# Two-layer compressed interaction network over gathered embeddings with a top MLP

A Trainium2 kernel in raw Bass, and a series of changes to it. Each change is traced through the code, then its result is given.

The batch of 1024 is handled in 64 blocks of 16 rows; gpsimd gathers embedding rows, and sync writes them to `fields_dram` and reloads them as repeated copies in `xrep` and rotated copies in `rot_low` and `rot_high`. For each block, vector fills a ring of five `prod` buffers with two L0 products and eight L1 products, and tensor multiplies them by `w0_sb` and `w1` weights into `out0` and `out1`. Scalar rounds six of the L1 products into `zh`, gpsimd and vector form the remainders `zl`, and scalar also applies the relus and writes the hidden half into `hrep` for the next layer. Vector sums the relus over the embedding dimension into `feat0` and `feat1`, which a three-layer MLP turns into `y`. Every order between engines is a counting semaphore, such as `prod_made`, `prod_used`, `hrep_made` and `split_rounded`, whose counts are computed from the block number.

## The inputs

The reference program's inputs, by name, type and shape:

~~~text
dense_ctx: float32 [1024, 16]
ids: int32 [1024, 32]
tbl_0: float32 [125000, 64]
tbl_1: float32 [125000, 64]
tbl_2: float32 [125000, 64]
tbl_3: float32 [1250, 64]
tbl_4: float32 [1000, 64]
tbl_5: float32 [1000, 64]
tbl_6: float32 [12500, 64]
tbl_7: float32 [12500, 64]
tbl_8: float32 [1000, 64]
tbl_9: float32 [12500, 64]
tbl_10: float32 [1000, 64]
tbl_11: float32 [1250, 64]
tbl_12: float32 [12500, 64]
tbl_13: float32 [1250, 64]
tbl_14: float32 [1000, 64]
tbl_15: float32 [1250, 64]
tbl_16: float32 [1000, 64]
tbl_17: float32 [12500, 64]
tbl_18: float32 [12500, 64]
tbl_19: float32 [12500, 64]
tbl_20: float32 [12500, 64]
tbl_21: float32 [1250, 64]
tbl_22: float32 [1000, 64]
tbl_23: float32 [1000, 64]
tbl_24: float32 [1250, 64]
tbl_25: float32 [1000, 64]
tbl_26: float32 [1250, 64]
tbl_27: float32 [1000, 64]
tbl_28: float32 [1250, 64]
tbl_29: float32 [1250, 64]
tbl_30: float32 [1000, 64]
tbl_31: float32 [1000, 64]
W_top1: float32 [208, 512]
b_top1: float32 [512]
W_top2: float32 [512, 256]
b_top2: float32 [256]
W_top3: float32 [256, 1]
L0_rec_W0: float32 [128, 1024]
L0_rec_b0: float32 [128]
L0_rec_W1: float32 [128, 2048]
L0_rec_b1: float32 [128]
~~~

## The kernel

This version passes the check below.

~~~python
import numpy as np
import concourse.bass as bass
from concourse import mybir
from contextlib import ExitStack
F32 = mybir.dt.float32
I32 = mybir.dt.int32
ALU = mybir.AluOpType
ACT = mybir.ActivationFunctionType
AX = mybir.AxisListType
P = 128
BATCH, FIELDS, DIM, DENSE = 1024, 32, 64, 16
OUT = 128
HID = OUT // 2
QUADS = P // FIELDS
ROWS = 16
COLS = ROWS * DIM
BLOCKS = BATCH // ROWS
BANK = 512
HALVES = COLS // BANK
ROTS = FIELDS // QUADS
L0_FULL = ROTS // 2
LOW = ROTS // 2
LEFT = FIELDS // 2
HBLKS = HID // FIELDS
PAIR = 2
HALF = ROTS // PAIR
L0_STEPS = LOW // PAIR
L1_STEPS = HBLKS * HALF
HREP_OPS = P // HID + QUADS
STEPS = L0_STEPS + L1_STEPS
RING = 5
SPLIT = (0, 1, 2, 4, 5, 6)
POOL_SPLIT = (1, 2, 4, 5, 6)
DVE_SPLIT = 0
PARTS = 3
NS, NPS = len(SPLIT), len(POOL_SPLIT)
L1_ORDER = (0, 1, 2, 3, 7, 4, 5, 6)
F32R = mybir.dt.float32r
GROUP = 4
GROUPS = FIELDS // GROUP
AHEAD = 3
TILES = BATCH // P
TILE_BLOCKS = P // ROWS
assert GROUPS == TILE_BLOCKS and HBLKS == HALVES == PAIR
PITCH = BATCH * DIM + 1024
H1, H2 = 512, 256
C1, C2 = H1 // P, H2 // P
MN = BATCH // BANK
def l0_base(n):
    return L0_STEPS + (n - 1) * STEPS
def l1_base(n):
    return n * STEPS + 2 * L0_STEPS
def l1_used(n, k):
    return l1_base(n) + L1_ORDER.index(k) + 1
def is_past(n, m):
    return not isinstance(n, int) or n > m
def is_first(n):
    return not is_past(n, 0)
LAST = BLOCKS - 1
LAST_BASE = l1_base(LAST) - L0_STEPS
L1_SLOT = [l1_base(b) % RING for b in range(2)]
assert 2 * STEPS % RING == 0
def cin_mlp(nc, ids, dense_t, w0_first, w0_second, w0l_first, w0l_second, w1, b0, b1, w_top1, b_top1, w_top2, b_top2, w_top3,
            tables, y):
    ctx = ExitStack()
    with ctx:
        def sb(name, shape, dt=F32):
            return ctx.enter_context(nc.sbuf_tensor(name, shape, dt))
        def pb(name, shape):
            return ctx.enter_context(nc.psum_tensor(name, shape, F32))
        def sem(name):
            return ctx.enter_context(nc.semaphore(name))
        fields_dram = nc.dram_tensor("fields_dram", (2 * FIELDS, PITCH), F32).ap()
        idx_first = sb("idx_first", [P, FIELDS], I32)
        idx = [sb(f"idx{g}", [P, GROUP], I32) for g in range(GROUPS)]
        emb = sb("emb", [P, FIELDS, DIM])
        rot_low = [sb(f"rot_low{b}", [P, LOW, COLS]) for b in range(2)]
        rot_high = sb("rot_high", [P, ROTS - LOW, COLS])
        xrep = sb("xrep", [P, COLS])
        prod = [sb(f"prod{r}", [P, PAIR, COLS]) for r in range(RING)]
        relu = sb("relu", [P, 2, COLS])
        relu0, relu1 = relu[:, 0, :], relu[:, 1, :]
        zh = [sb(f"zh{u}", [P, PAIR, COLS], F32R) for u in range(PARTS)]
        zl = [sb(f"zl{u}", [P, PAIR, COLS], F32R) for u in range(PARTS)]
        left_x = sb("left_x", [P, BANK])
        left_y = sb("left_y", [P, BANK])
        left_z = sb("left_z", [P, BANK])
        left_parts = sb("left_parts", [P, BANK], F32R)
        w0_sb = sb("w0_sb", [P, LOW, OUT])
        w0b_sb = sb("w0b_sb", [P, LOW, OUT])
        w0l_sb = sb("w0l_sb", [P, HALVES, OUT])
        w0lb_sb = sb("w0lb_sb", [P, HALVES, OUT])
        w0l_parts = sb("w0l_parts", [P, HALVES, OUT], F32R)
        w1h = sb("w1h", [P, NS * PAIR, OUT], F32R)
        w1l = sb("w1l", [P, NS * PAIR, OUT], F32R)
        w1_sb = sb("w1_sb", [P, L1_STEPS * PAIR, OUT])
        b0_sb = sb("b0_sb", [P, 1])
        b1_sb = sb("b1_sb", [P, 1])
        wt1_sb = sb("wt1_sb", [P, 2, H1])
        bt1_sb = sb("bt1_sb", [P, C1])
        wt2_sb = sb("wt2_sb", [P, C1, H2])
        bt2_sb = sb("bt2_sb", [P, C2])
        wt3_sb = sb("wt3_sb", [P, C2])
        feat0 = sb("feat0", [P, BATCH])
        feat1 = sb("feat1", [P, BATCH])
        h1_sb = [prod[c // PAIR][:, c % PAIR, :] for c in range(C1)]
        h2_sb = relu
        y_sb = prod[C1 // PAIR][0:1, 0, :]
        out0 = pb("out0", [P, COLS])
        out1 = pb("out1", [P, COLS])
        hrep = pb("hrep", [P, HBLKS, COLS])
        banks = [hrep[:, j // HALVES, (j % HALVES) * BANK:(j % HALVES + 1) * BANK] for j in range(4)] + \
                [out0[:, j * BANK:(j + 1) * BANK] for j in range(2)] + \
                [out1[:, j * BANK:(j + 1) * BANK] for j in range(2)]
        idx_first_loaded = sem("idx_first_loaded")
        idx_loaded = [sem(f"idx_loaded{g}") for g in range(GROUPS)]
        group_started = sem("group_started")
        gathered = [sem(f"gathered{g}") for g in range(GROUPS)]
        scratch_written = [sem(f"scratch_written{g}") for g in range(GROUPS)]
        xrep_loaded = sem("xrep_loaded")
        left_loaded = sem("left_loaded")
        rot_low_loaded = [[sem(f"rot_low_loaded{b}_{t}") for t in range(L0_STEPS)] for b in range(2)]
        rot_high_loaded = [sem(f"rot_high_loaded{t}") for t in range(L0_STEPS, HALF)]
        w0_loaded = sem("w0_loaded")
        w1_loaded = sem("w1_loaded")
        bias_loaded = sem("bias_loaded")
        top_loaded = sem("top_loaded")
        w0_folded = sem("w0_folded")
        w0l_rounded = sem("w0l_rounded")
        w0l_split = sem("w0l_split")
        w1_rounded = sem("w1_rounded")
        w1_split = sem("w1_split")
        zeroed = sem("zeroed")
        prod_made = sem("prod_made")
        prod_used = sem("prod_used")
        split_rounded = sem("split_rounded")
        pool_split_made = sem("pool_split_made")
        dve_split_made = sem("dve_split_made")
        left_made = sem("left_made")
        left_rounded = sem("left_rounded")
        left_split = sem("left_split")
        left_used = sem("left_used")
        relu0_made = sem("relu0_made")
        relu1_made = sem("relu1_made")
        hrep_made = sem("hrep_made")
        sum0_made = sem("sum0_made")
        sum1_made = sem("sum1_made")
        h1_done = sem("h1_done")
        h1_made = sem("h1_made")
        h2_done = sem("h2_done")
        h2_made = sem("h2_made")
        y_done = sem("y_done")
        y_made = sem("y_made")
        y_stored = sem("y_stored")
        block = ctx.enter_context(nc.Block())
        def split_made(n, k):
            if k == DVE_SPLIT:
                return dve_split_made, n + 1
            return pool_split_made, n * NPS + (POOL_SPLIT.index(k) + 1)
        def over_tiles(eng, period, end):
            full = TILES - 2
            with eng.Fori(0, full) as i:
                for v in range(TILE_BLOCKS):
                    period(i * TILE_BLOCKS + v, v, i + (1 + (v + AHEAD) // GROUPS))
            start = full * TILE_BLOCKS
            tail = start + TILE_BLOCKS - 1
            for n in range(start, tail):
                v = n % TILE_BLOCKS
                period(n, v, TILES - 1 if v + AHEAD < GROUPS else None)
            pairs = (end - tail) // 2
            with eng.Fori(0, pairs) as i:
                for u in range(2):
                    period(i * 2 + (tail + u), TILE_BLOCKS - 1 + u, None)
            for n in range(tail + 2 * pairs, end):
                period(n, n % TILE_BLOCKS, None)
        @block.gpsimd
        def _(pool):
            def gather(f, src, c):
                pool.indirect_dma_start(
                    out=emb[:, f, :], out_offset=None, in_=tables[f],
                    in_offset=bass.IndirectOffsetOnAxis(ap=src[:, c:c + 1], axis=0),
                ).then_inc(gathered[f // GROUP], 16)
            def load_idx(g, tile):
                pool.dma_start(idx[g][:, :], ids[bass.ds(tile * P, P), g * GROUP:(g + 1) * GROUP]
                               ).then_inc(idx_loaded[g], 16)
            def gather_group(g, tile):
                pool.wait_ge(idx_loaded[g], tile * 16)
                pool.sem_inc(group_started, 1)
                for c in range(GROUP):
                    gather(g * GROUP + c, idx[g], c)
            def split(n, k, slot):
                u = SPLIT.index(k)
                pool.wait_ge(split_rounded, n * NS + (u + 1))
                pool.tensor_tensor(zl[u % PARTS][:, :, :], prod[(slot + k) % RING][:, :, :],
                                   zh[u % PARTS][:, :, :].bitcast(F32), ALU.subtract).then_inc(pool_split_made, 1)
            def period(n, v, tile):
                slot = L1_SLOT[v % 2]
                for k in POOL_SPLIT:
                    split(n, k, slot)
                if tile is not None:
                    g = (v + AHEAD) % GROUPS
                    gather_group(g, tile)
                    if not (isinstance(tile, int) and g == GROUPS - 1):
                        after, tile_after = (g + 1) % GROUPS, tile + (g + 1) // GROUPS
                        pool.wait_ge(scratch_written[after], tile_after * 32)
                        load_idx(after, tile_after)
            pool.wait_ge(idx_first_loaded, 16)
            for f in range(FIELDS):
                gather(f, idx_first, f)
            for g in range(AHEAD + 1):
                load_idx(g, 1)
            for g in range(AHEAD):
                pool.wait_ge(scratch_written[g], 32)
                gather_group(g, 1)
            pool.wait_ge(scratch_written[AHEAD], 32)
            over_tiles(pool, period, LAST)
            for k in POOL_SPLIT:
                split(LAST, k, LAST_BASE)
        @block.sync
        def _(sp):
            def write_scratch(t, g):
                sp.wait_ge(gathered[g], (t + 1) * (16 * GROUP))
                for c in range(2):
                    row = c * FIELDS + g * GROUP
                    sp.dma_start(
                        fields_dram[row:row + GROUP, bass.ds(t * (P * DIM), P * DIM)].rearrange(
                            "f (p d) -> p f d", d=DIM),
                        emb[:, g * GROUP:(g + 1) * GROUP, :]).then_inc(scratch_written[g], 16)
            def scratch_ready(n):
                for g in range(GROUPS):
                    sp.wait_ge(scratch_written[g], n * (32 // TILE_BLOCKS) + 32)
            def load_rotations(n, t, tile, loaded):
                for q in range(QUADS):
                    row = t * PAIR * QUADS + q
                    rows = fields_dram[row:row + FIELDS, bass.ds(n * COLS, COLS)]
                    both = bass.AP(tensor=rows.tensor, offset=rows.offset,
                                   ap=[[PITCH, FIELDS], [QUADS * PITCH, PAIR], [1, COLS]])
                    sp.dma_start(tile[q * FIELDS:(q + 1) * FIELDS, :, :], both).then_inc(loaded, 16)
            def load_l0(n, b, new_tile=False):
                cols = bass.ds(n * COLS, COLS)
                if new_tile:
                    scratch_ready(n)
                if not is_first(n):
                    sp.wait_ge(prod_made, l0_base(n - 1) + L0_STEPS if is_past(n, 1) else L0_STEPS)
                for q in range(QUADS):
                    sp.dma_start(xrep[q * FIELDS:(q + 1) * FIELDS, :], fields_dram[0:FIELDS, cols]
                                 ).then_inc(xrep_loaded, 16)
                for t in range(L0_STEPS):
                    if is_past(n, 1):
                        sp.wait_ge(prod_made, l1_base(n - 2) + (HALF + t + 1))
                    load_rotations(n, t, rot_low[b][:, t * PAIR:(t + 1) * PAIR, :], rot_low_loaded[b][t])
                if not is_first(n):
                    sp.wait_ge(left_made, n)
                for tile, row in ((left_x, 0), (left_y, LEFT)):
                    for q in range(QUADS):
                        sp.dma_start(tile[q * FIELDS:(q + 1) * FIELDS, :],
                                     fields_dram[row:row + LEFT, cols].rearrange("i (h c) -> h i c", h=HALVES)
                                     ).then_inc(left_loaded, 16)
            def load_high(n):
                for t in range(L0_STEPS, HALF):
                    if not is_first(n):
                        sp.wait_ge(prod_made, l1_base(n - 1) + (HALF + t + 1))
                    at = (t - L0_STEPS) * PAIR
                    load_rotations(n, t, rot_high[:, at:at + PAIR, :], rot_high_loaded[t - L0_STEPS])
            def period(n, v, tile):
                load_l0(n + 2, v % 2, new_tile=v == TILE_BLOCKS - 2)
                load_high(n + 1)
                if tile is not None:
                    write_scratch(tile, (v + AHEAD) % GROUPS)
            sp.dma_start(idx_first[:, :], ids[0:P, :]).then_inc(idx_first_loaded, 16)
            for g in range(GROUPS):
                write_scratch(0, g)
            for n in range(2):
                load_l0(n, n, new_tile=n == 0)
            load_high(0)
            for g in range(AHEAD):
                write_scratch(1, g)
            over_tiles(sp, period, LAST - 1)
            load_high(LAST)
            sp.wait_ge(y_made, MN)
            sp.dma_start(y.rearrange("b o -> o b"), y_sb[0:1, :]).then_inc(y_stored, 16)
            sp.wait_ge(y_stored, 16)
        @block.scalar
        def _(act):
            act.dma_start(w0_sb[:, :, :], w0_first).then_inc(w0_loaded, 16)
            act.dma_start(w0b_sb[:, :, :], w0_second).then_inc(w0_loaded, 16)
            act.dma_start(w0l_sb[:, :, :], w0l_first).then_inc(w0_loaded, 16)
            act.dma_start(w0lb_sb[:, :, :], w0l_second).then_inc(w0_loaded, 16)
            act.dma_start(b0_sb[:, :], b0).then_inc(bias_loaded, 16)
            act.dma_start(b1_sb[:, :], b1).then_inc(bias_loaded, 16)
            act.dma_start(w1_sb[:, :, :], w1).then_inc(w1_loaded, 16)
            act.wait_ge(zeroed, 1)
            act.dma_start(feat0[0:DENSE, :], dense_t).then_inc(top_loaded, 16)
            act.dma_start(wt1_sb[:, :, :], w_top1).then_inc(top_loaded, 16)
            act.dma_start(bt1_sb[:, :], b_top1).then_inc(top_loaded, 16)
            act.dma_start(wt2_sb[:, :, :], w_top2).then_inc(top_loaded, 16)
            act.dma_start(bt2_sb[:, :], b_top2).then_inc(top_loaded, 16)
            act.dma_start(wt3_sb[:, :], w_top3).then_inc(top_loaded, 16)
            def finish_l0(n):
                act.wait_ge(left_used, n + 1)
                if not is_first(n):
                    act.wait_ge(sum0_made, n)
                act.activation(relu0[HID:P, :], out0[HID:P, :], ACT.Relu,
                               bias=b0_sb[HID:P, :]).then_inc(relu0_made, 1)
            def replicate_h(n, j):
                if j == 0:
                    act.wait_ge(left_used, n + 1)
                if not is_first(n):
                    act.wait_ge(prod_made, l1_base(n - 1) + (j + 1) * HALF)
                rows = HID if j == 0 else FIELDS
                for c in range(P // rows):
                    to = slice(c * rows, (c + 1) * rows)
                    h = slice(0, HID) if j == 0 else slice((c + j) % HBLKS * FIELDS, ((c + j) % HBLKS + 1) * FIELDS)
                    act.activation(hrep[to, j, :], out0[h, :], ACT.Relu, bias=b0_sb[h, :]).then_inc(hrep_made, 1)
            def finish_l1(n, base=None):
                base = l1_base(n) if base is None else base
                act.wait_ge(prod_used, base + L1_STEPS)
                if not is_first(n):
                    act.wait_ge(sum1_made, n)
                act.activation(relu1[:, :], out1[:, :], ACT.Relu, bias=b1_sb[:, :]).then_inc(relu1_made, 1)
            def round_left(n):
                act.wait_ge(left_made, n + 1)
                if not is_first(n):
                    act.wait_ge(left_used, n)
                act.activation(left_parts[:, :], left_z[:, :], ACT.Copy).then_inc(left_rounded, 1)
            def round_split(n, k, slot, base=None):
                base = l1_base(n) if base is None else base
                u = SPLIT.index(k)
                act.wait_ge(prod_made, base + (k + 1))
                if u >= PARTS:
                    act.wait_ge(prod_used, base + (L1_ORDER.index(SPLIT[u - PARTS]) + 1))
                elif not is_first(n):
                    before = max(w for w in range(NS) if w % PARTS == u)
                    act.wait_ge(prod_used, l1_used(n - 1, SPLIT[before]))
                act.activation(zh[u % PARTS][:, :, :], prod[(slot + k) % RING][:, :, :],
                               ACT.Copy).then_inc(split_rounded, 1)
            def period(n, b):
                slot = L1_SLOT[b]
                round_left(n + 1)
                for u in range(2):
                    round_split(n, SPLIT[u], slot)
                if not is_first(n):
                    finish_l1(n - 1)
                round_split(n, SPLIT[2], slot)
                finish_l0(n + 1)
                replicate_h(n + 1, 0)
                for u in range(3, NS):
                    round_split(n, SPLIT[u], slot)
                replicate_h(n + 1, 1)
            act.wait_ge(w0_folded, 4)
            act.activation(w0l_parts[:, :, :], w0l_sb[:, :, :], ACT.Copy).then_inc(w0l_rounded, 1)
            act.wait_ge(w1_loaded, 16)
            for u in range(NS):
                act.activation(w1h[:, u * PAIR:(u + 1) * PAIR, :],
                               w1_sb[:, SPLIT[u] * PAIR:(SPLIT[u] + 1) * PAIR, :], ACT.Copy).then_inc(w1_rounded, 1)
            act.wait_ge(bias_loaded, 32)
            round_left(0)
            finish_l0(0)
            replicate_h(0, 0)
            replicate_h(0, 1)
            for n in range(3):
                period(n, n % 2)
            with act.Fori(1, BLOCKS // 2 - 1) as i:
                period(i * 2 + 1, 1)
                period(i * 2 + 2, 0)
            finish_l1(LAST - 1)
            for u in range(NS):
                round_split(LAST, SPLIT[u], LAST_BASE, LAST_BASE)
            finish_l1(LAST, LAST_BASE)
            act.wait_ge(top_loaded, 96)
            for j in range(C1 * MN):
                c, half = j // MN, j % MN
                act.wait_ge(h1_done, j + 1)
                act.activation(h1_sb[c][:, half * BANK:(half + 1) * BANK], banks[j], ACT.Relu,
                               bias=bt1_sb[:, c:c + 1]).then_inc(h1_made, 1)
            for j in range(C2 * MN):
                c, half = j // MN, j % MN
                act.wait_ge(h2_done, j + 1)
                act.activation(h2_sb[:, c, half * BANK:(half + 1) * BANK], banks[j], ACT.Relu,
                               bias=bt2_sb[:, c:c + 1]).then_inc(h2_made, 1)
            for half in range(MN):
                act.wait_ge(y_done, half + 1)
                act.activation(y_sb[0:1, half * BANK:(half + 1) * BANK], banks[C2 * MN + half][0:1, :],
                               ACT.Copy).then_inc(y_made, 1)
        @block.vector
        def _(dve):
            nc.vector.memset(feat0[:, :], 0.0).then_inc(zeroed, 1)
            dve.wait_ge(w0_loaded, 64)
            for rows, k in ((slice(FIELDS, HID), slice(0, 1)), (slice(HID, P), slice(0, 1)), (slice(0, P), slice(1, LOW))):
                nc.vector.tensor_tensor(w0_sb[rows, k, :], w0_sb[rows, k, :], w0b_sb[rows, k, :],
                                        ALU.add).then_inc(w0_folded, 1)
            nc.vector.tensor_tensor(w0l_sb[:, :, :], w0l_sb[:, :, :], w0lb_sb[:, :, :], ALU.add).then_inc(w0_folded, 1)
            dve.wait_ge(w0l_rounded, 1)
            for q in (1, 3):
                rows = slice(q * FIELDS, (q + 1) * FIELDS)
                nc.vector.tensor_tensor(w0l_parts[rows, :, :], w0l_sb[rows, :, :],
                                        w0l_parts[rows, :, :].bitcast(F32), ALU.subtract).then_inc(w0l_split, 1)
            for u in range(NS):
                dve.wait_ge(w1_rounded, u + 1)
                nc.vector.tensor_tensor(w1l[:, u * PAIR:(u + 1) * PAIR, :],
                                        w1_sb[:, SPLIT[u] * PAIR:(SPLIT[u] + 1) * PAIR, :],
                                        w1h[:, u * PAIR:(u + 1) * PAIR, :].bitcast(F32),
                                        ALU.subtract).then_inc(w1_split, 1)
            def twice(ap):
                return ap.unsqueeze(1).broadcast_to([P, PAIR, COLS])
            def product(slot, in0, in1):
                nc.vector.tensor_tensor(prod[slot % RING][:, :, :], in0, in1, ALU.mult).then_inc(prod_made, 1)
            def wait_l1_freed(n, k):
                if k in SPLIT:
                    dve.wait_ge(*split_made(n, k))
                else:
                    dve.wait_ge(prod_used, l1_used(n, k))
            def products_l0(n, b, slot, nth, before=None):
                dve.wait_ge(xrep_loaded, (n + 1) * (16 * QUADS))
                for t in range(L0_STEPS):
                    dve.wait_ge(rot_low_loaded[b][t], nth * (16 * QUADS))
                    if before is not None:
                        wait_l1_freed(before, L1_STEPS - RING + t)
                    product(slot + t, twice(xrep[:, :]), rot_low[b][:, t * PAIR:(t + 1) * PAIR, :])
                    if t == 0:
                        dve.wait_ge(left_loaded, (n + 1) * (2 * 16 * QUADS))
                        if not is_first(n):
                            dve.wait_ge(left_split, n)
                        nc.vector.tensor_tensor(left_z[:, :], left_x[:, :], left_y[:, :], ALU.mult).then_inc(left_made, 1)
                dve.wait_ge(left_rounded, n + 1)
                nc.vector.tensor_tensor(left_parts[HID:P, :], left_z[HID:P, :],
                                        left_parts[HID:P, :].bitcast(F32), ALU.subtract).then_inc(left_split, 1)
            def split(n, slot):
                u = SPLIT.index(DVE_SPLIT)
                dve.wait_ge(split_rounded, n * NS + (u + 1))
                nc.vector.tensor_tensor(zl[u % PARTS][:, :, :], prod[(slot + DVE_SPLIT) % RING][:, :, :],
                                        zh[u % PARTS][:, :, :].bitcast(F32), ALU.subtract).then_inc(dve_split_made, 1)
            def products_l1(n, b, slot, base, l0_steps=L0_STEPS):
                for k in range(L1_STEPS):
                    j, t = k // HALF, k % HALF
                    if t == 0:
                        dve.wait_ge(hrep_made, n * HREP_OPS + (HREP_OPS if j else HREP_OPS - QUADS))
                    if j == 0 and t >= L0_STEPS:
                        dve.wait_ge(rot_high_loaded[t - L0_STEPS], (n + 1) * (16 * QUADS))
                    if k >= RING:
                        if k - RING in SPLIT:
                            dve.wait_ge(*split_made(n, k - RING))
                        else:
                            dve.wait_ge(prod_used, base + (L1_ORDER.index(k - RING) + 1))
                    elif k >= RING - l0_steps:
                        dve.wait_ge(prod_used, base + (k - RING + 1))
                    elif is_first(n):
                        if base + (k - RING + 1) > 0:
                            dve.wait_ge(prod_used, base + (k - RING + 1))
                    else:
                        wait_l1_freed(n - 1, L1_STEPS - RING + l0_steps + k)
                    tiles, at = (rot_low[b], t) if t < L0_STEPS else (rot_high, t - L0_STEPS)
                    product(slot + k, twice(hrep[:, j, :]), tiles[:, at * PAIR:(at + 1) * PAIR, :])
                    if k == DVE_SPLIT + 2:
                        split(n, slot)
                    if k == 5 and not is_first(n):
                        sum_l1(n - 1)
            def sum_l0(n):
                dve.wait_ge(relu0_made, n + 1)
                nc.vector.tensor_reduce(feat0[HID:P, bass.ds(n * ROWS, ROWS)],
                                        relu0[HID:P, :].rearrange("p (r d) -> p r d", d=DIM),
                                        AX.X, ALU.add).then_inc(sum0_made, 1)
            def sum_l1(n):
                dve.wait_ge(relu1_made, n + 1)
                nc.vector.tensor_reduce(feat1[:, bass.ds(n * ROWS, ROWS)],
                                        relu1[:, :].rearrange("p (r d) -> p r d", d=DIM),
                                        AX.X, ALU.add).then_inc(sum1_made, 1)
            def period(n, b, nth_next):
                products_l0(n + 1, 1 - b, L1_SLOT[b] - L0_STEPS, nth_next, None if is_first(n) else n - 1)
                sum_l0(n)
                products_l1(n, b, L1_SLOT[b], l1_base(n))
            products_l0(0, 0, 0, 1)
            period(0, 0, 1)
            with dve.Fori(0, BLOCKS // 2 - 1) as i:
                period(i * 2 + 1, 1, i + 2)
                period(i * 2 + 2, 0, i + 2)
            sum_l0(LAST)
            products_l1(LAST, LAST % 2, LAST_BASE, LAST_BASE, 0)
            sum_l1(LAST)
        @block.tensor
        def _(pe):
            def step(slot, s, w, out, start, stop):
                pe.wait_ge(prod_made, s + 1)
                for j in range(PAIR):
                    for half in range(HALVES):
                        c = slice(half * BANK, (half + 1) * BANK)
                        mm = nc.tensor.matmul(out[:, c], w[:, j, :], prod[slot % RING][:, j, c],
                                              start=start and j == 0, stop=stop and j == PAIR - 1)
                mm.then_inc(prod_used, 1)
            def matmuls_l0(n, s, slot):
                if not is_first(n):
                    pe.wait_ge(relu0_made, n)
                    pe.wait_ge(hrep_made, n * HREP_OPS)
                for t in range(L0_STEPS):
                    step(slot + t, s + t, w0_sb[:, t * PAIR:(t + 1) * PAIR, :], out0, t == 0, False)
                pe.wait_ge(left_split, n + 1)
                for half in range(HALVES):
                    mm = nc.tensor.matmul(out0[:, half * BANK:(half + 1) * BANK], w0l_parts[:, half, :],
                                          left_parts[:, :], start=False, stop=True)
                mm.then_inc(left_used, 1)
            def matmuls_l1(n, s, slot):
                if not is_first(n):
                    pe.wait_ge(relu1_made, n)
                for at, k in enumerate(L1_ORDER):
                    start, stop = at == 0, at == L1_STEPS - 1
                    if k not in SPLIT:
                        step(slot + k, s + k, w1_sb[:, k * PAIR:(k + 1) * PAIR, :], out1, start, stop)
                        continue
                    u = SPLIT.index(k)
                    pe.wait_ge(*split_made(n, k))
                    for j in range(PAIR):
                        for part, (w, z) in enumerate(((w1h, zh[u % PARTS]), (w1l, zh[u % PARTS]), (w1h, zl[u % PARTS]))):
                            for half in range(HALVES):
                                c = slice(half * BANK, (half + 1) * BANK)
                                mm = nc.tensor.matmul(out1[:, c], w[:, u * PAIR + j, :], z[:, j, c],
                                                      start=start and j == 0 and part == 0,
                                                      stop=stop and j == PAIR - 1 and part == 2)
                    mm.then_inc(prod_used, 1)
            def period(n, b):
                matmuls_l0(n + 1, l0_base(n + 1), L1_SLOT[b] - L0_STEPS)
                matmuls_l1(n, l1_base(n), L1_SLOT[b])
            pe.wait_ge(w0_folded, 4)
            pe.wait_ge(w0l_split, 2)
            matmuls_l0(0, 0, 0)
            pe.wait_ge(w1_split, NS)
            period(0, 0)
            with pe.Fori(0, BLOCKS // 2 - 1) as i:
                period(i * 2 + 1, 1)
                period(i * 2 + 2, 0)
            matmuls_l1(LAST, LAST_BASE, LAST_BASE)
            pe.wait_ge(top_loaded, 96)
            pe.wait_ge(sum0_made, BLOCKS)
            pe.wait_ge(sum1_made, BLOCKS)
            for c in range(C1):
                for half in range(MN):
                    cols = slice(half * BANK, (half + 1) * BANK)
                    for k, feat in enumerate((feat0, feat1)):
                        mm = nc.tensor.matmul(banks[c * MN + half], wt1_sb[:, k, c * P:(c + 1) * P], feat[:, cols],
                                              start=k == 0, stop=k == 1)
                    mm.then_inc(h1_done, 1)
            pe.wait_ge(h1_made, C1 * MN)
            for c in range(C2):
                for half in range(MN):
                    cols = slice(half * BANK, (half + 1) * BANK)
                    for k in range(C1):
                        mm = nc.tensor.matmul(banks[c * MN + half], wt2_sb[:, k, c * P:(c + 1) * P],
                                              h1_sb[k][:, cols], start=k == 0, stop=k == C1 - 1)
                    mm.then_inc(h2_done, 1)
            pe.wait_ge(h2_made, C2 * MN)
            for half in range(MN):
                cols = slice(half * BANK, (half + 1) * BANK)
                for k in range(C2):
                    mm = nc.tensor.matmul(banks[C2 * MN + half][0:1, :], wt3_sb[:, k:k + 1], h2_sb[:, k, cols],
                                          start=k == 0, stop=k == C2 - 1)
                mm.then_inc(y_done, 1)
def lay_out(inputs):
    a = {name: np.asarray(v) for name, v in inputs.items()}
    i = np.arange(FIELDS)
    w0 = a["L0_rec_W0"].reshape(OUT, FIELDS, FIELDS)
    w1 = a["L0_rec_W1"].reshape(OUT, HID, FIELDS)
    first = np.stack([w0[:, i, (i + r) % FIELDS].T for r in range(LEFT + 1)])
    second = np.stack([w0[:, (i + r) % FIELDS, i].T for r in range(LEFT + 1)])
    w1r = np.stack([np.stack([w1[:, j * FIELDS + i, (i + r) % FIELDS].T for j in range(HBLKS)])
                    for r in range(FIELDS)])
    w1r = w1r.reshape(ROTS, QUADS, HBLKS, FIELDS, OUT)
    w1q = np.stack([np.stack([w1r[:, q, (q + j) % HBLKS] for j in range(HBLKS)])
                    for q in range(QUADS)])
    full = lambda w: w[:LEFT].reshape(LOW, P, OUT).transpose(1, 0, 2)
    def left(w):
        t = np.zeros((QUADS, HALVES, LEFT, HALVES, OUT), w.dtype)
        for half in range(HALVES):
            t[:, half, :, half, :] = w[LEFT, :LEFT]
        return t.reshape(P, HALVES, OUT)
    top1 = a["W_top1"]
    pad = np.zeros((HID - DENSE, H1), top1.dtype)
    tile0 = np.concatenate([top1[HID + OUT:], pad, top1[:HID]])
    return {
        "ids": a["ids"], "dense_t": a["dense_ctx"].T,
        "w0_first": full(first), "w0_second": full(second),
        "w0l_first": left(first), "w0l_second": left(second),
        "w1": w1q.transpose(0, 3, 1, 2, 4).reshape(P, L1_STEPS * PAIR, OUT),
        "b0": a["L0_rec_b0"].reshape(P, 1), "b1": a["L0_rec_b1"].reshape(P, 1),
        "w_top1": np.stack([tile0, top1[HID:HID + OUT]], axis=1),
        "b_top1": a["b_top1"].reshape(C1, P).T,
        "w_top2": a["W_top2"].reshape(C1, P, H2).transpose(1, 0, 2),
        "b_top2": a["b_top2"].reshape(C2, P).T,
        "w_top3": a["W_top3"].reshape(C2, P).T,
        **{f"tbl_{f}": a[f"tbl_{f}"] for f in range(FIELDS)},
    }
def kernel(**inputs):
    import concourse.bacc as bacc
    from concourse.bass_utils import run_bass_kernel_spmd
    nc = bacc.Bacc("TRN2", target_bir_lowering=False, num_devices=1)
    arrays, aps = {}, {}
    for name, a in lay_out(inputs).items():
        a = np.ascontiguousarray(a)
        arrays[f"in_{name}"] = a
        aps[name] = nc.dram_tensor(f"in_{name}", a.shape, mybir.dt.from_np(a.dtype), kind="ExternalInput").ap()
    y = nc.dram_tensor("out_y", (BATCH, 1), F32, kind="ExternalOutput").ap()
    tables = [aps.pop(f"tbl_{f}") for f in range(FIELDS)]
    cin_mlp(nc, tables=tables, y=y, **aps)
    r = run_bass_kernel_spmd(nc, [arrays], core_ids=[0])
    return r.results[0]["out_y"]
~~~

## The check

Each version is built for the chip and then run in the instruction-level simulator with its race detector on. The run must end, and the outputs must be finite and agree with the reference within bounds. A version can fail by a data race (a PSUM bank conflict among them), a semaphore race, a deadlock, NaN or inf, wrong values, a read of memory that it has not written, or a refusal by the build. The simulator fills memory that was never written with NaN and refuses most reads of bytes that still belong to an earlier tile.

## Change 1, to the kernel above

~~~diff
--- before.py
+++ after.py
@@ -103,9 +103,9 @@
         wt3_sb = sb("wt3_sb", [P, C2])
         feat0 = sb("feat0", [P, BATCH])
         feat1 = sb("feat1", [P, BATCH])
+        y_sb = sb("y_sb", [1, BATCH])
         h1_sb = [prod[c // PAIR][:, c % PAIR, :] for c in range(C1)]
         h2_sb = relu
-        y_sb = prod[C1 // PAIR][0:1, 0, :]
         out0 = pb("out0", [P, COLS])
         out1 = pb("out1", [P, COLS])
         hrep = pb("hrep", [P, HBLKS, COLS])
@@ -195,8 +195,7 @@
                                    zh[u % PARTS][:, :, :].bitcast(F32), ALU.subtract).then_inc(pool_split_made, 1)
             def period(n, v, tile):
                 slot = L1_SLOT[v % 2]
-                for k in POOL_SPLIT:
-                    split(n, k, slot)
+                split(n, POOL_SPLIT[0], slot)
                 if tile is not None:
                     g = (v + AHEAD) % GROUPS
                     gather_group(g, tile)
~~~

This change gives `y_sb` its own `[1, BATCH]` SBUF tensor in place of a view of `prod`, and has the gpsimd `period` call `split` for `POOL_SPLIT[0]` alone rather than for every member. Two things are to be checked: whether `y_sb` fits in SBUF beside the other buffers, and whether `pool_split_made` reaches every count that `split_made` returns to its waiters.

Per partition, the `sb` calls ahead of the new line take: `emb` 8,192 bytes, `rot_low` 32,768, `rot_high` 16,384, `xrep` 4,096, `prod` 40,960, `relu` 8,192, `zh` and `zl` 49,152, the four left tiles 8,192, the five `w0` tiles 7,168, the three `w1` tiles 20,480, `wt1_sb` and `wt2_sb` 8,192, `feat0` and `feat1` 8,192, and the index, bias and `wt3_sb` tiles 296. That is 212,264. The Trainium skill's SBUF page leaves 224 − 16, about 208 KiB. Even before padding, about 600 bytes remain.

`y_sb` has one row of 1,024 floats, but its 4,096 bytes are reserved on all 128 partitions. The allocation cannot be placed.

`period` now adds 1 to `pool_split_made` per block. Vector's block 0 product k = 7 waits for `split_made(0, 2)`, which is 2. The second increment needs `split_rounded` at 8, hence `prod_made` at 16, while vector is parked at 11. This circle would deadlock, but the allocation comes before any engine code and the build stops there.

Verdict: the build refuses it.

Result: the version was refused by the build.

~~~text
AssertionError: ran out of SBUF while allocating tensor y_sb (dt.float32[1, 1024]); need 4096B, have 320B (base=229024, top=229344)
  line 600, in kernel: cin_mlp(nc, tables=tables, y=y, **aps)
  line 106, in cin_mlp: y_sb = sb("y_sb", [1, BATCH])
  line 68, in sb: return ctx.enter_context(nc.sbuf_tensor(name, shape, dt))
~~~

## Change 2, to the kernel above

~~~diff
--- before.py
+++ after.py
@@ -101,6 +101,7 @@
         wt2_sb = sb("wt2_sb", [P, C1, H2])
         bt2_sb = sb("bt2_sb", [P, C2])
         wt3_sb = sb("wt3_sb", [P, C2])
+        sums0 = w0b_sb[:, :, :].rearrange("p k o -> p (k o)")
         feat0 = sb("feat0", [P, BATCH])
         feat1 = sb("feat1", [P, BATCH])
         h1_sb = [prod[c // PAIR][:, c % PAIR, :] for c in range(C1)]
@@ -145,6 +146,7 @@
         hrep_made = sem("hrep_made")
         sum0_made = sem("sum0_made")
         sum1_made = sem("sum1_made")
+        feat0_made = sem("feat0_made")
         h1_done = sem("h1_done")
         h1_made = sem("h1_made")
         h2_done = sem("h2_done")
@@ -296,11 +298,11 @@
             act.dma_start(wt2_sb[:, :, :], w_top2).then_inc(top_loaded, 16)
             act.dma_start(bt2_sb[:, :], b_top2).then_inc(top_loaded, 16)
             act.dma_start(wt3_sb[:, :], w_top3).then_inc(top_loaded, 16)
-            def finish_l0(n):
+            def finish_l0(n, b, pair):
                 act.wait_ge(left_used, n + 1)
-                if not is_first(n):
-                    act.wait_ge(sum0_made, n)
-                act.activation(relu0[HID:P, :], out0[HID:P, :], ACT.Relu,
+                if b == 0 and not is_first(n):
+                    act.wait_ge(sum0_made, pair)
+                act.activation(relu0[b * HID:(b + 1) * HID, :], out0[HID:P, :], ACT.Relu,
                                bias=b0_sb[HID:P, :]).then_inc(relu0_made, 1)
             def replicate_h(n, j):
                 if j == 0:
@@ -334,7 +336,7 @@
                     act.wait_ge(prod_used, l1_used(n - 1, SPLIT[before]))
                 act.activation(zh[u % PARTS][:, :, :], prod[(slot + k) % RING][:, :, :],
                                ACT.Copy).then_inc(split_rounded, 1)
-            def period(n, b):
+            def period(n, b, pair_next):
                 slot = L1_SLOT[b]
                 round_left(n + 1)
                 for u in range(2):
@@ -342,7 +344,7 @@
                 if not is_first(n):
                     finish_l1(n - 1)
                 round_split(n, SPLIT[2], slot)
-                finish_l0(n + 1)
+                finish_l0(n + 1, 1 - b, pair_next)
                 replicate_h(n + 1, 0)
                 for u in range(3, NS):
                     round_split(n, SPLIT[u], slot)
@@ -355,17 +357,22 @@
                                w1_sb[:, SPLIT[u] * PAIR:(SPLIT[u] + 1) * PAIR, :], ACT.Copy).then_inc(w1_rounded, 1)
             act.wait_ge(bias_loaded, 32)
             round_left(0)
-            finish_l0(0)
+            finish_l0(0, 0, 0)
             replicate_h(0, 0)
             replicate_h(0, 1)
             for n in range(3):
-                period(n, n % 2)
+                period(n, n % 2, (n + 1) // 2)
             with act.Fori(1, BLOCKS // 2 - 1) as i:
-                period(i * 2 + 1, 1)
-                period(i * 2 + 2, 0)
+                period(i * 2 + 1, 1, i + 1)
+                period(i * 2 + 2, 0, i + 1)
             finish_l1(LAST - 1)
             for u in range(NS):
                 round_split(LAST, SPLIT[u], LAST_BASE, LAST_BASE)
+            act.wait_ge(sum0_made, BLOCKS // 2)
+            to = feat0[HID:P, :].rearrange("p (m b r) -> p b m r", b=2, r=ROWS)
+            for b in range(2):
+                act.activation(to[:, b], sums0[b * HID:(b + 1) * HID, :].rearrange("p (m r) -> p m r", r=ROWS),
+                               ACT.Copy).then_inc(feat0_made, 1)
             finish_l1(LAST, LAST_BASE)
             act.wait_ge(top_loaded, 96)
             for j in range(C1 * MN):
@@ -455,26 +462,27 @@
                         split(n, slot)
                     if k == 5 and not is_first(n):
                         sum_l1(n - 1)
-            def sum_l0(n):
-                dve.wait_ge(relu0_made, n + 1)
-                nc.vector.tensor_reduce(feat0[HID:P, bass.ds(n * ROWS, ROWS)],
-                                        relu0[HID:P, :].rearrange("p (r d) -> p r d", d=DIM),
+            def sum_l0(pair):
+                dve.wait_ge(relu0_made, (pair + 1) * 2)
+                nc.vector.tensor_reduce(sums0[:, bass.ds(pair * ROWS, ROWS)],
+                                        relu0[:, :].rearrange("p (r d) -> p r d", d=DIM),
                                         AX.X, ALU.add).then_inc(sum0_made, 1)
             def sum_l1(n):
                 dve.wait_ge(relu1_made, n + 1)
                 nc.vector.tensor_reduce(feat1[:, bass.ds(n * ROWS, ROWS)],
                                         relu1[:, :].rearrange("p (r d) -> p r d", d=DIM),
                                         AX.X, ALU.add).then_inc(sum1_made, 1)
-            def period(n, b, nth_next):
+            def period(n, b, nth_next, pair=None):
                 products_l0(n + 1, 1 - b, L1_SLOT[b] - L0_STEPS, nth_next, None if is_first(n) else n - 1)
-                sum_l0(n)
+                if pair is not None:
+                    sum_l0(pair)
                 products_l1(n, b, L1_SLOT[b], l1_base(n))
             products_l0(0, 0, 0, 1)
             period(0, 0, 1)
             with dve.Fori(0, BLOCKS // 2 - 1) as i:
-                period(i * 2 + 1, 1, i + 2)
+                period(i * 2 + 1, 1, i + 2, i)
                 period(i * 2 + 2, 0, i + 2)
-            sum_l0(LAST)
+            sum_l0(LAST // 2)
             products_l1(LAST, LAST % 2, LAST_BASE, LAST_BASE, 0)
             sum_l1(LAST)
         @block.tensor
@@ -529,7 +537,7 @@
                 period(i * 2 + 2, 0)
             matmuls_l1(LAST, LAST_BASE, LAST_BASE)
             pe.wait_ge(top_loaded, 96)
-            pe.wait_ge(sum0_made, BLOCKS)
+            pe.wait_ge(feat0_made, 2)
             pe.wait_ge(sum1_made, BLOCKS)
             for c in range(C1):
                 for half in range(MN):
~~~

This change stacks the L0 relu of two blocks in the halves of `relu0`, reduces them once per pair into `sums0`, a view of `w0b_sb`, and copies the sums into `feat0` at the end. Two things are to be checked: whether each half of `relu0` is rewritten only after `sum_l0` has read it, and whether the `sums0` copies put every block's sums in its own `feat0` columns.

Scalar's `finish_l0` writes block n to half b = n % 2 of `relu0`, and `sum_l0(pair)` reads both halves after `relu0_made` reaches `(pair + 1) * 2`. Before block 2m, scalar executes `act.wait_ge(sum0_made, pair)` with pair = m, so the reduction of pair m − 1 has finished. Block 2m + 1 needs no wait of its own: it follows that wait on scalar's queue. Vector makes that sum in `period(2m − 1)` ahead of `products_l1`, so the wait can be met. Neither half is overwritten early.

`sums0` has 4 × 128 = 512 columns, and 32 pairs × 16 rows fill exactly 512. The old contents of `w0b_sb` are spent: vector waits for `w0l_rounded`, which scalar makes after `w0_folded` reaches 4. `sum_l0` is called 31 times in the loop and once after it, so `sum0_made` reaches 32. Sum column m·16 + r of half b goes to `feat0` column (2m + b)·16 + r, the columns of block 2m + b. Tensor then waits for both copies through `feat0_made`.

Verdict: it passes the check.

Result: the version passed the check.

## Change 3, to the kernel above

~~~diff
--- before.py
+++ after.py
@@ -562,9 +562,6 @@
     second = np.stack([w0[:, (i + r) % FIELDS, i].T for r in range(LEFT + 1)])
     w1r = np.stack([np.stack([w1[:, j * FIELDS + i, (i + r) % FIELDS].T for j in range(HBLKS)])
                     for r in range(FIELDS)])
-    w1r = w1r.reshape(ROTS, QUADS, HBLKS, FIELDS, OUT)
-    w1q = np.stack([np.stack([w1r[:, q, (q + j) % HBLKS] for j in range(HBLKS)])
-                    for q in range(QUADS)])
     full = lambda w: w[:LEFT].reshape(LOW, P, OUT).transpose(1, 0, 2)
     def left(w):
         t = np.zeros((QUADS, HALVES, LEFT, HALVES, OUT), w.dtype)
@@ -578,7 +575,7 @@
         "ids": a["ids"], "dense_t": a["dense_ctx"].T,
         "w0_first": full(first), "w0_second": full(second),
         "w0l_first": left(first), "w0l_second": left(second),
-        "w1": w1q.transpose(0, 3, 1, 2, 4).reshape(P, L1_STEPS * PAIR, OUT),
+        "w1": w1r.reshape(ROTS, QUADS, HBLKS, FIELDS, OUT).transpose(1, 3, 2, 0, 4).reshape(P, L1_STEPS * PAIR, OUT),
         "b0": a["L0_rec_b0"].reshape(P, 1), "b1": a["L0_rec_b1"].reshape(P, 1),
         "w_top1": np.stack([tile0, top1[HID:HID + OUT]], axis=1),
         "b_top1": a["b_top1"].reshape(C1, P).T,
~~~

This change drops the per-quadrant reordering of `w1r` in `lay_out` and builds the `w1` array from `w1r` by one reshape and transpose. Two things are to be checked: whether the transposed axes flatten into the step and pair order by which `w1_sb` is indexed, and whether each partition quadrant of `w1_sb` holds weights of the same hidden block that `replicate_h` puts there in `hrep`.

After the reshape, `w1r` has axes rotation, quadrant, hidden block, field and output. `transpose(1, 3, 2, 0, 4)` gives quadrant, field, block, rotation, output. The middle index is therefore j·8 + rotation. Step k = j·4 + t reads `k * PAIR` and the next one, which are rotations 2t and 2t + 1, the same two that `load_rotations` puts in the pair. The step and pair order is right.

`replicate_h(n, 0)` copies 64 hidden rows twice, so quadrant q of `hrep[:, 0, :]` holds hidden block q % 2. `replicate_h(n, 1)` uses `(c + j) % HBLKS`, so quadrant q of `hrep[:, 1, :]` holds block (q + 1) % 2. In general quadrant q holds block (q + j) % 2.

The new array gives every quadrant the weights of block j. Quadrants 0 and 2 agree, but quadrants 1 and 3 hold block 1 − j. On 64 of the 128 partitions, in all eight L1 steps, each product is multiplied by another hidden unit's weight. `out1`, `feat1` and finally `y` receive wrong sums.

Verdict: it gives wrong values.

Result: the version gave wrong values.

~~~text
output 0 (1024, 1): relative error 1.389e-01 (under 2e-2 is asked for); farthest at (440, 0): 53.190025329589844 for 33.957645416259766
~~~

## Change 4, to the kernel above

~~~diff
--- before.py
+++ after.py
@@ -411,6 +411,10 @@
                 else:
                     dve.wait_ge(prod_used, l1_used(n, k))
             def products_l0(n, b, slot, nth, before=None):
+                dve.wait_ge(left_loaded, (n + 1) * (2 * 16 * QUADS))
+                if not is_first(n):
+                    dve.wait_ge(left_split, n)
+                nc.vector.tensor_tensor(left_z[:, :], left_x[:, :], left_y[:, :], ALU.mult).then_inc(left_made, 1)
                 dve.wait_ge(xrep_loaded, (n + 1) * (16 * QUADS))
                 for t in range(L0_STEPS):
                     dve.wait_ge(rot_low_loaded[b][t], nth * (16 * QUADS))
@@ -418,13 +422,9 @@
                         wait_l1_freed(before, L1_STEPS - RING + t)
                     product(slot + t, twice(xrep[:, :]), rot_low[b][:, t * PAIR:(t + 1) * PAIR, :])
                     if t == 0:
-                        dve.wait_ge(left_loaded, (n + 1) * (2 * 16 * QUADS))
-                        if not is_first(n):
-                            dve.wait_ge(left_split, n)
-                        nc.vector.tensor_tensor(left_z[:, :], left_x[:, :], left_y[:, :], ALU.mult).then_inc(left_made, 1)
-                dve.wait_ge(left_rounded, n + 1)
-                nc.vector.tensor_tensor(left_parts[HID:P, :], left_z[HID:P, :],
-                                        left_parts[HID:P, :].bitcast(F32), ALU.subtract).then_inc(left_split, 1)
+                        dve.wait_ge(left_rounded, n + 1)
+                        nc.vector.tensor_tensor(left_parts[HID:P, :], left_z[HID:P, :],
+                                                left_parts[HID:P, :].bitcast(F32), ALU.subtract).then_inc(left_split, 1)
             def split(n, slot):
                 u = SPLIT.index(DVE_SPLIT)
                 dve.wait_ge(split_rounded, n * NS + (u + 1))
~~~

This change moves the `left_z` product to the head of `products_l0`, before the `xrep_loaded` wait, and the `left_parts` subtraction to just after the first rotation product. Two things are to be checked: whether `left_loaded` can reach its count before any of the block's rotation products is issued, and whether `left_rounded` can reach its count when only the first of them has been issued.

Each block adds 2 tiles × 4 quadrants × 16 = 128 to `left_loaded`. Ahead of those DMAs, `load_l0(n)` waits (blocks 0 and 1 have fewer of these waits) for `prod_made` at `l0_base(n - 1) + L0_STEPS`, which is block n − 1's L0 products, for at most `l1_base(n - 2)` + 6, which is block n − 2's L1, and for `left_made` at n. Vector has issued all of these before it enters `products_l0(n)`. The wait at the head needs no rotation product of block n. The `left_split` wait at n shows that both readers of the old `left_z` have finished.

`round_left(n)` needs `left_made` at n + 1, made by the first instruction of `products_l0(n)`, and `left_used` at n, made by tensor's `matmuls_l0(n - 1)`. From block 2 on, scalar reaches it after `period(n - 2)`, whose last wait is `l1_base(n - 2)` + 8. Those inputs belong to blocks already produced, so `left_rounded` reaches n + 1 without block n's second product. Tensor still reads `left_parts` after `left_split` at n + 1, and scalar rewrites it after `left_used`.

Verdict: it passes the check.

Result: the version passed the check.

## Change 5, on top of change 2

~~~diff
--- before.py
+++ after.py
@@ -418,6 +418,10 @@
                 else:
                     dve.wait_ge(prod_used, l1_used(n, k))
             def products_l0(n, b, slot, nth, before=None):
+                dve.wait_ge(left_loaded, (n + 1) * (2 * 16 * QUADS))
+                if not is_first(n):
+                    dve.wait_ge(left_split, n)
+                nc.vector.tensor_tensor(left_z[:, :], left_x[:, :], left_y[:, :], ALU.mult).then_inc(left_made, 1)
                 dve.wait_ge(xrep_loaded, (n + 1) * (16 * QUADS))
                 for t in range(L0_STEPS):
                     dve.wait_ge(rot_low_loaded[b][t], nth * (16 * QUADS))
@@ -425,13 +429,9 @@
                         wait_l1_freed(before, L1_STEPS - RING + t)
                     product(slot + t, twice(xrep[:, :]), rot_low[b][:, t * PAIR:(t + 1) * PAIR, :])
                     if t == 0:
-                        dve.wait_ge(left_loaded, (n + 1) * (2 * 16 * QUADS))
-                        if not is_first(n):
-                            dve.wait_ge(left_split, n)
-                        nc.vector.tensor_tensor(left_z[:, :], left_x[:, :], left_y[:, :], ALU.mult).then_inc(left_made, 1)
-                dve.wait_ge(left_rounded, n + 1)
-                nc.vector.tensor_tensor(left_parts[HID:P, :], left_z[HID:P, :],
-                                        left_parts[HID:P, :].bitcast(F32), ALU.subtract).then_inc(left_split, 1)
+                        dve.wait_ge(left_rounded, n + 1)
+                        nc.vector.tensor_tensor(left_parts[HID:P, :], left_z[HID:P, :],
+                                                left_parts[HID:P, :].bitcast(F32), ALU.subtract).then_inc(left_split, 1)
             def split(n, slot):
                 u = SPLIT.index(DVE_SPLIT)
                 dve.wait_ge(split_rounded, n * NS + (u + 1))
@@ -441,7 +441,7 @@
                 for k in range(L1_STEPS):
                     j, t = k // HALF, k % HALF
                     if t == 0:
-                        dve.wait_ge(hrep_made, n * HREP_OPS + (HREP_OPS if j else HREP_OPS - QUADS))
+                        dve.wait_ge(hrep_made, n * (HBLKS * QUADS) + (j + 1) * QUADS)
                     if j == 0 and t >= L0_STEPS:
                         dve.wait_ge(rot_high_loaded[t - L0_STEPS], (n + 1) * (16 * QUADS))
                     if k >= RING:
~~~

This change moves the `left_z` product to the head of `products_l0` and the `left_parts` subtraction behind the first rotation product, and restates the `hrep_made` wait with `QUADS` increments per hidden block. Two things are to be checked: whether `left_rounded` can reach its count after only one rotation product, and whether the `hrep_made` counts in `products_l1` agree with the increments made by `replicate_h`.

`left_made` for block n is now made ahead of its rotation products. Scalar's `round_left(n)` needs that count and `left_used` at n, which comes from `matmuls_l0(n - 1)`. Neither needs block n's second rotation product, so `left_rounded` is reached and the subtraction is safe.

`replicate_h` adds 2 to `hrep_made` for j = 0 and 4 for j = 1, which is 6 per block. The new wait counts 8 per block: `n * (HBLKS * QUADS) + (j + 1) * QUADS`. Block 0 passes, since 4 is under 6 and 8 is met by `replicate_h(1, 0)`. Block 1 passes j = 0 at 12.

At block 1, k = 4, vector waits for 16. `prod_made` stands at `l1_base(1)` + 4 = 18. Scalar has finished `replicate_h(2, 0)`, so `hrep_made` is 14. Its next instruction, `round_split` for product 4, waits for `prod_made` at 19, the product that vector is holding back. The missing increments come from `replicate_h(2, 1)`, behind that rounding. Vector and scalar wait for each other.

Verdict: it deadlocks.

Result: the version deadlocked.

~~~text
DeadlockException: Deadlock detected!
simulate(): machine quiescent with 22 timeline(s) still parked — deadlock:
  Core 0: DVE waits for ACT, ACT waits for DVE.
  The program has branches, so an instruction said to be still to come may never run.
  Core 0: DVE is stuck at I-2940 (RegisterAlu, just before kernel.py:414): hrep_made (Sem155) is 14 and must be >= 16. ACT I-2558 (Activation, kernel.py:316) would add 1, but comes 6 instructions after I-2549, where ACT is stuck; 21 more instructions would add to it.
  Core 0: ACT is stuck at I-2549 (EventSemaphore, just before kernel.py:337): prod_made (Sem144) is 18 and must be >= 19. DVE I-2879 (TensorTensor, kernel.py:414) adds 1 on each pass of its loop, and DVE is stuck in that loop at I-2940; 27 more instructions would add to it.
[cut]
~~~

## Change 6, on top of change 2

~~~diff
--- before.py
+++ after.py
@@ -537,7 +537,7 @@
                 period(i * 2 + 2, 0)
             matmuls_l1(LAST, LAST_BASE, LAST_BASE)
             pe.wait_ge(top_loaded, 96)
-            pe.wait_ge(feat0_made, 2)
+            pe.wait_ge(sum0_made, BLOCKS)
             pe.wait_ge(sum1_made, BLOCKS)
             for c in range(C1):
                 for half in range(MN):
@@ -570,9 +570,6 @@
     second = np.stack([w0[:, (i + r) % FIELDS, i].T for r in range(LEFT + 1)])
     w1r = np.stack([np.stack([w1[:, j * FIELDS + i, (i + r) % FIELDS].T for j in range(HBLKS)])
                     for r in range(FIELDS)])
-    w1r = w1r.reshape(ROTS, QUADS, HBLKS, FIELDS, OUT)
-    w1q = np.stack([np.stack([w1r[:, q, (q + j) % HBLKS] for j in range(HBLKS)])
-                    for q in range(QUADS)])
     full = lambda w: w[:LEFT].reshape(LOW, P, OUT).transpose(1, 0, 2)
     def left(w):
         t = np.zeros((QUADS, HALVES, LEFT, HALVES, OUT), w.dtype)
@@ -586,7 +583,7 @@
         "ids": a["ids"], "dense_t": a["dense_ctx"].T,
         "w0_first": full(first), "w0_second": full(second),
         "w0l_first": left(first), "w0l_second": left(second),
-        "w1": w1q.transpose(0, 3, 1, 2, 4).reshape(P, L1_STEPS * PAIR, OUT),
+        "w1": w1r.reshape(ROTS, QUADS, HBLKS, FIELDS, OUT).transpose(1, 3, 2, 0, 4).reshape(P, L1_STEPS * PAIR, OUT),
         "b0": a["L0_rec_b0"].reshape(P, 1), "b1": a["L0_rec_b1"].reshape(P, 1),
         "w_top1": np.stack([tile0, top1[HID:HID + OUT]], axis=1),
         "b_top1": a["b_top1"].reshape(C1, P).T,
~~~

This change makes the tensor engine wait for `sum0_made` at `BLOCKS` instead of `feat0_made` before the top layers, and builds `w1` from `w1r` without the per-quadrant reordering. Two things are to be checked: whether the `sum0_made` wait can be met and covers the last writes of `feat0`, and whether each quadrant of `w1_sb` matches the hidden block that `hrep` holds there.

In the version it starts from, `sum_l0(pair)` adds 1 to `sum0_made` per pair of blocks. Vector calls it for pairs 0 to 30 in its loop and once more as `sum_l0(LAST // 2)`, so the count ends at 32. Tensor now executes `pe.wait_ge(sum0_made, BLOCKS)`, which is 64. Even a reachable count would not cover `feat0`: its upper half is written by scalar's two copies from `sums0`, which signal `feat0_made`.

Tensor therefore stops before its first top-layer matmul, and `h1_done` stays at 0. Scalar waits for `h1_done` at 1 in front of its first `h1_sb` activation, so it does not come to `y_made`. Sync waits for `y_made` at 2. The kernel cannot end.

The `w1` array is a second fault. Quadrant q of `hrep` holds hidden block (q + j) % 2, while `w1` now has block j in every quadrant, so quadrants 1 and 3 are mismatched. That spoils values only, and the tensor engine is stuck before `y` exists.

Verdict: it deadlocks.

Result: the version deadlocked.

~~~text
DeadlockException: Deadlock detected!
simulate(): machine quiescent with 17 timeline(s) still parked — deadlock:
  core 0 I-2459: parked on SemWait { wait: SyncWait { sync_type: semaphore, id: 164, ant_name: Some("y_made"), wait_mode: sem_ge_imm, wait_value: Some(2), wait_reg: None }, receive_overhead_ns: 0 }
  core 0 I-2760: parked on SemWait { wait: SyncWait { sync_type: semaphore, id: 159, ant_name: Some("h1_done"), wait_mode: sem_ge_imm, wait_value: Some(1), wait_reg: None }, receive_overhead_ns: 8 }
  core 0 I-2762: parked on DeviceAcquire { device: Engine { engine: Activation, component: WAIT_STAGE }, role: OTHER, parts: DeviceParts { mask: 65535, mode: 0 } }
  core 0 I-2764: parked on DeviceAcquire { device: Engine { engine: Activation, component: WAIT_STAGE }, role: OTHER, parts: DeviceParts { mask: 65535, mode: 0 } }
[cut]
~~~

## Change 7, to the kernel above

~~~diff
--- before.py
+++ after.py
@@ -434,7 +434,7 @@
                 for k in range(L1_STEPS):
                     j, t = k // HALF, k % HALF
                     if t == 0:
-                        dve.wait_ge(hrep_made, n * HREP_OPS + (HREP_OPS if j else HREP_OPS - QUADS))
+                        dve.wait_ge(hrep_made, n * (HBLKS * QUADS) + (j + 1) * QUADS)
                     if j == 0 and t >= L0_STEPS:
                         dve.wait_ge(rot_high_loaded[t - L0_STEPS], (n + 1) * (16 * QUADS))
                     if k >= RING:
@@ -445,8 +445,7 @@
                     elif k >= RING - l0_steps:
                         dve.wait_ge(prod_used, base + (k - RING + 1))
                     elif is_first(n):
-                        if base + (k - RING + 1) > 0:
-                            dve.wait_ge(prod_used, base + (k - RING + 1))
+                        dve.wait_ge(prod_used, base + (k - RING + 1))
                     else:
                         wait_l1_freed(n - 1, L1_STEPS - RING + l0_steps + k)
                     tiles, at = (rot_low[b], t) if t < L0_STEPS else (rot_high, t - L0_STEPS)
~~~

This change restates the `hrep_made` wait in `products_l1` as `QUADS` increments per hidden block, and drops the condition that skipped non-positive `prod_used` counts in the first block. Two things are to be checked: whether every `prod_used` count now waited for in the first block is valid and reachable, and whether the `hrep_made` counts agree with the increments that `replicate_h` makes.

In block 0 the base is `l1_base(0)` = 4, so the branch covers k = 0, 1 and 2 with counts 0, 1 and 2 of `prod_used`. A wait for 0 holds from the start. Counts 1 and 2 come from the two steps of `matmuls_l0(0)`, whose products vector has already made. These waits are met.

`replicate_h` adds 2 and then 4 to `hrep_made`, 6 per block, while the new wait assumes 8 per block. Block 0 asks for 4 and 8: its own two `replicate_h` calls give 6 without any L1 product, and `replicate_h(1, 0)` needs `prod_made` at 8 and `left_used` at 2 from `matmuls_l0(1)`, so 8 is reached. Block 1 asks for 12 at j = 0, which two whole blocks supply.

At block 1, k = 4, the wait is 16. Vector has made 14 + 4 = 18 products. Scalar, past `replicate_h(2, 0)`, has brought `hrep_made` to 14 and is at `round_split` for product 4, waiting for `prod_made` at 19. Vector cannot make that product before `replicate_h(2, 1)`, which stands behind the same rounding. The circle is closed.

Verdict: it deadlocks.

Result: the version deadlocked.

~~~text
DeadlockException: Deadlock detected!
simulate(): machine quiescent with 22 timeline(s) still parked — deadlock:
  Core 0: ACT waits for DVE, DVE waits for ACT.
  The program has branches, so an instruction said to be still to come may never run.
  Core 0: ACT is stuck at I-2550 (EventSemaphore, just before kernel.py:335): prod_made (Sem144) is 18 and must be >= 19. DVE I-2873 (TensorTensor, kernel.py:407) adds 1 on each pass of its loop, and DVE is stuck in that loop at I-2939; 27 more instructions would add to it.
  Core 0: DVE is stuck at I-2939 (RegisterAlu, just before kernel.py:407): hrep_made (Sem155) is 14 and must be >= 16. ACT I-2559 (Activation, kernel.py:314) would add 1, but comes 6 instructions after I-2550, where ACT is stuck; 21 more instructions would add to it.
[cut]
~~~
